# A change to a kernel

A Trainium2 kernel in raw Bass. Each change is traced through the code before it is run; then its result is given, and at the end why.

## The kernel

This version passes the check below. Parts that the changes do not touch are left out, as marked.

~~~python
import math
from contextlib import ExitStack
import numpy as np
import concourse.bass as bass
import concourse.mybir as mybir
from concourse.alu_op_type import AluOpType as ALU
P = 128
T = 512
NBLK = 16
NCH = 4
DM = 256
DI = 512
SW = 64.0
AMIN = -104.0
SMALL = {}
_at = 0
for _n, _w in (("dtb", 8), ("alog", 8), ("dcol", 4), ("lng", 4), ("lnb", 4), ("bg", 4), ("cw", 20), ("cb", 5),
               ("lnw", 8), ("lnbf", 8)):
    SMALL[_n] = (_at, _at + _w)
    _at += _w
NSMALL = _at
SETS = {"Exp": "natural_log_exp_and_others", "Ln": "natural_log_exp_and_others", "Gelu": "gelu_and_others",
        "Silu": "silu_and_others"}
SWITCH = 1.3
PLACE = {"ln1": -2.2, "conv": -1.9, "dt": -1.8, "ssm": -1.5, "yout": -1.64, "skip": -0.1, "gate": -1.1,
         "out": -0.63, "ln3": -0.95, "fc": -0.9, "proj": -0.8}
AHEAD = 4
EPS = 0.05
class Token(tuple):
    def __new__(cls, sem, value, when):
        t = tuple.__new__(cls, (sem, value))
        t.when = when
        return t
class Engine:
    def __init__(self, sem, kind):
        self.sem = sem
        self.kind = kind
        self.count = 0
        self.queue = []
        self.met = {}
        self.free_at = 0.0
        self.due = 0.0
        self.table = None
    def wait(self, *tokens):
        for t in tokens:
            if t is None:
                continue
            if isinstance(t, list):
                self.wait(*t)
                continue
            sem, value = t
            self.due = max(self.due, t.when)
            if self.met.get(id(sem), 0) >= value:
                continue
            self.met[id(sem)] = value
            self.queue.append(lambda e, sem=sem, value=value: e.wait_ge(sem, value))
# ... lines 57 to 81 left out
    def spend(self, name, args, kw):
        self.free_at = max(self.free_at, self.due) + self.guess(name, args, kw)
        self.due = 0.0
        return self.free_at + (0.2 if self.kind == "PE" else 0.08)
    def do(self, waits, name, *args, **kw):
        self.wait(*waits)
        if self.kind == "ACT":
            self.load(args[2].name)
        self.count += 1
        sem = self.sem
        method = {
            "matmul": lambda e: e.matmul(*args, **kw), "transpose": lambda e: e.transpose(*args, **kw),
            "activation": lambda e: e.activation(*args, **kw),
            "tensor_tensor": lambda e: e.tensor_tensor(*args, **kw),
            "tensor_scalar": lambda e: e.tensor_scalar(*args, **kw),
            "scalar_tensor_tensor": lambda e: e.scalar_tensor_tensor(*args, **kw),
            "tensor_copy": lambda e: e.tensor_copy(*args, **kw), "memset": lambda e: e.memset(*args, **kw),
            "bn_stats": lambda e: e.bn_stats(*args, **kw), "bn_aggr": lambda e: e.bn_aggr(*args, **kw),
        }[name]
        self.queue.append(lambda e: method(e).then_inc(sem, 1))
        return Token(sem, self.count, self.spend(name, args, kw))
    def holds(self, func):
        if func == "Tanh":
            return self.table in ("gelu_and_others", "silu_and_others")
        return func not in SETS or self.table == SETS[func]
    def load(self, func):
        if not self.holds(func):
            name = SETS.get(func, "silu_and_others")
            self.table = name
            self.free_at += SWITCH
            self.queue.append(lambda e: e.preload_act_table_set(name))
    def quiet(self, name, *args, **kw):
        self.spend(name, args, kw)
        if name == "matmul":
            self.queue.append(lambda e: e.matmul(*args, **kw))
        else:
            self.queue.append(lambda e: e.transpose(*args, **kw))
    def dma(self, waits, sem, value, out, in_, transpose=False):
        self.wait(*waits)
        self.free_at = max(self.free_at, self.due) + (1.3 if transpose else 0.7)
        self.due = 0.0
        if transpose:
            self.queue.append(lambda e: e.dma_start(out, in_, transpose=True).then_inc(sem, 16))
        else:
            self.queue.append(lambda e: e.dma_start(out, in_).then_inc(sem, 16))
        return Token(sem, value, self.free_at + 2.0)
class Need:
    def __init__(self, engine, *keys, banks=0, func=None, lock=None):
        self.engine = engine
        self.keys = keys
        self.banks = banks
        self.func = func
        self.lock = lock
def build(nc, x_d, small_d, const_d, c16_d, lnw_d, win_d, wg_d, wout_d, wfc_d, wpj_d, out_d):
    f32 = mybir.dt.float32
    f16 = mybir.dt.float16
    ACT = mybir.ActivationFunctionType
    ctx = ExitStack()
    with ctx:
        def sb(name, shape, dt=f32):
            return ctx.enter_context(nc.sbuf_tensor(name, shape, dt))
        def sem(name):
            return ctx.enter_context(nc.semaphore(name))
        PE, V, A, G, SP = (Engine(sem(n), k) for n, k in (("s_pe", "PE"), ("s_dve", "DVE"), ("s_act", "ACT"),
# ... lines 146 to 157 left out
        const = sb("const", [P, 3 * P + 2])
        ident, smask, rep = const[:, 0:P], const[:, P:2 * P], const[64:80, 2 * P:3 * P]
        ul = sb("ul", [P, 2, P], f16)
        upto, after = ul[:, 0, :], ul[:, 1, :]
        ones16 = sb("ones16", [P, P], f16)[:, :]
        def sm(n):
            return small[:, SMALL[n][0]:SMALL[n][1]]
        NIN = 1024 + 512 + 48 + 8
# ... lines 166 to 176 left out
        gam = sb("gam", [P, 4])
        mhalf = sb("mhalf", [P, NCH])
        x = sb("x", [P, NCH, DM])
        x2 = sb("x2", [P, 2, NCH, DM])
        xnT = sb("xnT", [P, 3, 2, NCH, 2, P], f16)
        x3T = sb("x3T", [P, 2, NCH, 2, P], f16)
        cat = sb("cat", [P, 2, 4, T], f16)
        caty = sb("caty", [P, 2, 4, T], f16)
        xbuf = sb("xbuf", [P, 5, T + 3])
        cv = sb("cv", [P, 2, 5, T])
        sz = sb("sz", [P, 2, T])
        tg = sb("tg", [P, 2, T])
        Xd = sb("Xd", [P, NCH, T])
        EM = sb("EM", [P, 2, 8, P])
        segR = sb("segR", [P, 2, 8, P], f16)
        segL = sb("segL", [P, 2, P], f16)
        pick = sb("pick", [P, NCH, 8, 16], f16)
        ec = sb("ec", [P, T])
        dec = sb("dec", [P, NCH])
        yT = sb("yT", [P, 4, T])
        yhl = sb("yhl", [P, 2, 4, T], f16)
        th = sb("th", [P, T])
        yf = yT
        crest = th[:, 0:P]
        ch1, ch2 = (th[:, P + 64 * n:P + 64 * n + 64].bitcast(f16) for n in range(2))
        BE = th[:, :].rearrange("p (c e n) -> p c e n", c=NCH, e=8)
        bum = th[:, :].rearrange("p (c f) -> p c f", c=NCH)
        h = sb("h", [P, 2, 1024])
        hn = sb("hn", [P, 2, 1024])
        hb = sb("hb", [P, 2, 1024], f16)
        hT = sb("hT", [P, 2, 2, 8, P], f16)
        st1 = sb("st1", [P, NCH, 6])
        mv1 = sb("mv1", [P, NCH, 2])
        rs1 = sb("rs1", [P, NCH])
        st3 = sb("st3", [P, NCH, 6])
        mv3 = sb("mv3", [P, NCH, 2])
        rs3 = sb("rs3", [P, NCH])
        sty = sb("sty", [P, NCH, 6])
        mvy = sb("mvy", [P, NCH, 2])
        rsy = sb("rsy", [P, NCH])
        nmy = sb("nmy", [P, NCH])
        hsum = sb("hsum", [P, NCH, 2])
        hmu = sb("hmu", [P, NCH])
        hvar = sb("hvar", [P, NCH])
        hsq = sb("hsq", [P, 1024], f16)
        rsh = sb("rsh", [P, NCH])
        u = sb("u", [P, 2, NCH, 8])
        dtt = sb("dtt", [P, 5, NCH, 8])
        dtv = sb("dtv", [P, 2, NCH, 8])
        ahl = sb("ahl", [P, 2, 2, NCH, 32], f16)
        esuf = sb("esuf", [P, NCH, 8])
        Gm = sb("Gm", [P, NCH, P])
        S = sb("S", [P, 5, P])
        banks = [ctx.enter_context(nc.psum_tensor(f"bank{n}", [P, T], f32)) for n in range(8)]
        free = [(b, None) for b in banks]
        dn = {}
        locked = set()
        def when(t):
            return 0.0 if t is None else max([when(q) for q in t] + [0.0]) if isinstance(t, list) else t.when
        def take():
            return free.pop(min(range(len(free)), key=lambda k: when(free[k][1])))
        def give(bank, token):
            free.append((bank, token))
        def old(name, n):
            return dn[name, n] if n >= 0 else None
        def start_of(need):
            t = need.engine.free_at
            for k in need.keys:
                if not isinstance(k[1], tuple) and k[1] < 0:
                    continue
                if k not in dn:
                    return None
                t = max(t, when(dn[k]))
            if need.banks:
                if len(free) < need.banks:
                    return None
                t = max(t, sorted(when(f) for _, f in free)[need.banks - 1])
            if need.lock and need.lock in locked:
                return None
            if need.func and not A.holds(need.func):
                t += SWITCH
            return t
        x_v = x_d.rearrange("b (i c p) d -> (b i) p c d", c=NCH, p=P)
        out_v = out_d.rearrange("b (i c p) d -> (b i) p c d", c=NCH, p=P)
        def load_x(i, free_t=None):
            dn["x", i] = SP.dma([free_t], s_x, 16 * (i + 1), x[:, :, :], x_v[i])
        load_x(0)
        tc = SP.dma([], s_w[0], 16, const[:, :], const_d[:, 0:3 * P + 2])
        ulf = Gm[:, 2:4, :]
        tu = SP.dma([], s_w[7], 16, ulf, const_d[:, 3 * P + 2:5 * P + 2].rearrange("p (a b) -> p a b", a=2))
        ts = SP.dma([], s_w[1], 16, small[:, :], small_d)
        wst = [h[:, :, :].rearrange("p c f -> p (c f)")[:, 0:NIN], yT[:, :, :].rearrange("p c f -> p (c f)")[:, 0:NIN]]
        for n, (lo, hi) in enumerate(((XS0, NIN), (0, XS0))):
            for k in range(2):
                tw = SP.dma([], s_w[2 + 6 * n], 16 * (k + 1), wst[k][:, lo:hi], win_d[k * P:(k + 1) * P, lo:hi])
            dn["wst", n] = tw
        wgs, wos = Xd[:, :, :], EM[:, :, :, :].rearrange("p a e t -> p (a e t)").rearrange("p (k n) -> p k n", k=8)
        wfs = hT[:, :, :, :, :].rearrange("p n a f t -> p (n a f t)").bitcast(f32)
        wps = cat[:, :, :, :].rearrange("p a f t -> p (a f t)").bitcast(f32)
        junk = caty[:, :, :, :].rearrange("p a f t -> p (a f t)").bitcast(f32)
        ones = tg[:, 0, 0:P]
        t_ones = V.do([], "memset", ones, 1.0)
        t_ones = V.do([], "memset", ones16, 1.0)
        t_mh = V.do([], "memset", mhalf[:, :], -0.5)
        t_ul = V.do([tu], "tensor_copy", ul[:, :, :], ulf)
        t_cw = V.do([ts], "tensor_scalar", cws[:, :, :], sm("cw").rearrange("p (j k) -> p j k", j=5), 1.0 / SW, None,
                    ALU.mult)
        t_bg = V.do([ts], "tensor_scalar", bgh[:, :], sm("bg"), 0.5, None, ALU.mult)
        def rsqrt(waits, dst, var):
            v = V.do(waits, "tensor_scalar", dst, var, 1e-5, None, ALU.add)
            return G.do([v, t_mh], "tensor_tensor", dst, dst, mhalf[:, 0:dst.shape[1]], ALU.pow)
        def loads():
            for n in range(2):
                SP.dma([], s_k, 16 * (3 * n + 1), ahl[:, n, :, :, :],
                       c16_d[:, 0:256].rearrange("p (q c r) -> p q c r", q=2, c=NCH))
                SP.dma([], s_k, 16 * (3 * n + 2), segR[:, n, :, :],
                       c16_d[:, 256:1280].rearrange("p (e t) -> p e t", e=8))
                dn["tk", 0] = SP.dma([], s_k, 16 * (3 * n + 3), pick[:, 2 * n:2 * n + 2, :, :],
                                     c16_d[:, 1280 + 256 * n:1536 + 256 * n].rearrange("p (c e m) -> p c e m", c=2, e=8))
            yield Need(SP, ("xnT", 0))
            dn["twg", 0] = SP.dma([], s_w[3], 16, wgs, wg_d.rearrange("(k p) n -> p k n", p=P))
            dn["two", 0] = SP.dma([], s_w[4], 16, wos, wout_d.rearrange("(k p) n -> p k n", p=P))
            yield Need(SP, ("xnT", 1))
            dn["twf", 0] = SP.dma([], s_w[5], 16, wfs.rearrange("p (k n) -> p k n", k=2),
                                  wfc_d.rearrange("(k p) n -> p k n", p=P))
            dn["twp", 0] = SP.dma([], s_w[6], 16, wps.rearrange("p (k n) -> p k n", k=8),
                                  wpj_d.rearrange("(k p) n -> p k n", p=P))
            dn["tl", 0] = SP.dma([], s_k2, 16, lnwb[:, :], lnw_d)
        def prep_win():
            for n, (lo, hi), key in ((0, (XS0, NIN), "win"), (1, (0, XS0), "win0")):
                yield Need(A, ("wst", n))
                for k in range(2):
                    a = A.do([dn["wst", n]], "activation", win[:, 0, k, lo:hi], wst[k][:, lo:hi], ACT.Copy, scale=SW)
                    v = V.do([a], "scalar_tensor_tensor", win[:, 1, k, lo:hi], wst[k][:, lo:hi], SW,
                             win[:, 0, k, lo:hi], ALU.mult, ALU.subtract)
                dn[key, 0] = v
                if n == 0:
                    yield Need(A)
                    a = A.do([ts], "activation", aneg[:, :], sm("alog"), ACT.Exp)
                    dn["an", 0] = V.do([a], "tensor_scalar", aneg[:, :], aneg[:, :], -1.0, None, ALU.mult)
        def prep_rest():
            yield Need(A, ("win0", 0), ("xs", 0), ("twg", 0))
            a1 = A.do([dn["twg", 0]], "activation", wg[:, 0, :, :], wgs, ACT.Copy, scale=SW)
            dn["wg", 0] = V.do([a1], "scalar_tensor_tensor", wg[:, 1, :, :].rearrange("p k n -> p (k n)"),
                               wgs.rearrange("p k n -> p (k n)"), SW, wg[:, 0, :, :].rearrange("p k n -> p (k n)"),
                               ALU.mult, ALU.subtract)
            for half, s in ((0, SW), (1, SW / 2)):
                yield Need(A, ("two", 0))
                k0 = 4 * half
                a1 = A.do([dn["two", 0]], "activation", wout[:, 0, k0:k0 + 4, :], wos[:, k0:k0 + 4, :], ACT.Copy, scale=s)
                v = V.do([a1], "scalar_tensor_tensor",
                         wout[:, 1, k0:k0 + 4, :].rearrange("p k n -> p (k n)"),
                         wos[:, k0:k0 + 4, :].rearrange("p k n -> p (k n)"), s,
# ... lines 330 to 335 left out
            dn["gam", 0] = a2
            yield Need(PE, ("gam", 0), banks=1)
            b, f = take()
            m = PE.do([a1, a2, t_ones, f], "matmul", b[:, 0:2], ones, gam[:, 0:2], start=True, stop=True)
            dn["ones", 0] = m
            v = V.do([m], "tensor_scalar", gam[:, 2:4], b[:, 0:2], 1.0 / 262144.0, 1e-6, ALU.mult, ALU.add)
            v = V.do([v], "tensor_scalar", gam[:, 2:4], gam[:, 2:4], 0.5, None, ALU.mult)
            v = V.do([v], "tensor_scalar", gam[:, 0:2], gam[:, 2:4], -1.0, None, ALU.mult)
            give(b, v)
            neg = junk
            for n, (src, dst) in enumerate(((wfs, wfc[:, :, :].rearrange("p k n -> p (k n)")),
                                            (wps, wpj[:, :, :].rearrange("p k n -> p (k n)")))):
                yield Need(V)
                below = V.do([v, a2], "tensor_scalar", neg, src, gam[:, n:n + 1], None, ALU.is_lt)
                v = V.do([below], "scalar_tensor_tensor", dst, src, gam[:, 2 + n:3 + n], neg, ALU.is_gt, ALU.subtract)
            for n in range(2):
                yield Need(PE, ("win0", 0), banks=1)
                b, f = take()
                PE.wait(v, t_ul, f)
                for k in range(2):
                    m = PE.do([], "matmul", b[:, :], ones16, wfc[:, k, n * T:(n + 1) * T], start=(k == 0), stop=(k == 1))
                dn["csum", n] = m
                yield Need(V, ("csum", n))
                for k in range(2):
                    w = V.do([m, v], "scalar_tensor_tensor", wfc[:, k, n * T:(n + 1) * T], b[:, :], -1.0 / DM,
                             wfc[:, k, n * T:(n + 1) * T], ALU.mult, ALU.add)
                give(b, w)
            v = w
            dn["wq", 0] = v
            bhl = hT[:, 0]
            bsrc = sm("lnbf").unsqueeze(2).broadcast_to([P, 8, P])
            yield Need(V)
            v1 = V.do([v], "tensor_copy", bhl[:, 0], bsrc)
            v2 = V.do([v1], "tensor_tensor", bhl[:, 1], bsrc, bhl[:, 0], ALU.subtract)
            dn["bhl", 0] = v2
            yield Need(PE, ("bhl", 0), banks=1)
            b, f = take()
            PE.wait(v1, v2, f)
            for k in range(8):
                for part in range(2):
                    m = PE.do([], "matmul", b[:, 0:DM], bhl[:, part, k, :], wpj[:, k, :],
                              start=(k == 0 and part == 0), stop=(k == 7 and part == 1))
            dn["r0", 0] = V.do([m], "tensor_copy", r0[:, :], b[:, 0:DM])
            give(b, dn["r0", 0])
            dn["r0_mm", 0] = m
        def three(b_ap, lhs, rhs, waits, ks):
            PE.wait(*waits)
            seq = [(k, q) for k in ks for q in ((0, 0), (0, 1), (1, 0))]
            for n, (k, (p, q)) in enumerate(seq):
                if n + 1 < len(seq):
                    PE.quiet("matmul", b_ap, lhs(p, k), rhs(q, k), start=(n == 0), stop=False)
                else:
                    m = PE.do([], "matmul", b_ap, lhs(p, k), rhs(q, k), start=False, stop=True)
            return m
        def hilo_T(a_waits, src, dst, sems, count, done, war):
            yield Need(A, *a_waits, ("hb_free0", 0), *war, lock="hb")
            locked.add("hb")
            ready = [old(*k) for k in war]
            a = A.do([dn[k] for k in a_waits] + [dn["hb_free0", 0]], "activation", hb[:, 0, :], src, ACT.Copy)
            dn["hb", done] = a
            yield Need(SP, ("hb", done))
            t_hi = SP.dma([a] + ready, sems[0], 16 * count, dst[0], hb[:, 0, :], transpose=True)
            yield Need(V, ("hb", done), ("hb_free1", 0))
            v = V.do([a, dn["hb_free1", 0]], "tensor_tensor", hb[:, 1, :], src, hb[:, 0, :], ALU.subtract)
            dn["split", done] = v
            dn["hb_free0", 0] = [t_hi, v]
            yield Need(SP, ("split", done))
            t_lo = SP.dma([v] + ready, sems[1], 16 * count, dst[1], hb[:, 1, :], transpose=True)
            dn["hb_free1", 0] = t_lo
            locked.remove("hb")
            dn[done] = [t_hi, t_lo]
        dn["hb_free0", 0] = dn["hb_free1", 0] = None
        def stats(src, waits, st, mv, rs, war):
            for c in range(NCH):
                b1 = V.do(waits, "bn_stats", st[:, c, :], src[:, c, :])
            for c in range(NCH):
                b2 = V.do([b1], "bn_aggr", mv[:, c, :], st[:, c, :])
            return rsqrt([b2, war], rs[:, :], mv[:, :, 1])
# ... lines 414 to 426 left out
        def conv(i):
            xt, xb = xnT[:, i % 3], xbuf
            yield Need(PE, ("xnT", i), ("win", 0), ("u_read", i - 2), banks=1)
            b, f = take()
            for c in range(NCH):
                m = three(b[:, 8 * c:8 * c + 8], lambda p, k: xt[:, p, c, k, :],
# ... lines 433 to 435 left out
            dn["u", i] = V.do([m, old("u_read", i - 2)], "scalar_tensor_tensor", u[:, i % 2, :, :],
                              b[:, 0:32].rearrange("p (c e) -> p c e", c=NCH), 1.0 / SW,
                              sm("dtb").unsqueeze(1).broadcast_to([P, NCH, 8]), ALU.mult, ALU.add)
            give(b, dn["u", i])
            yield Need(V, ("xs_v", i - 1))
            for js, w in ((slice(0, 4), P), (slice(4, 5), 48)):
                if i % 2 == 0:
                    halo = V.do([old("xs_v", i - 1)], "memset", xbuf[0:w, js, 0:3], 0.0)
# ... lines 444 to 475 left out
        def silu(i):
            cs = cv[:, i % 2]
            yield Need(A, ("conv4", i), ("bb_read", i - 1), func="Silu")
            A.do([dn["conv4", i], old("bb_read", i - 1)], "activation", xbuf[64:80, 4, 3:T + 3], cs[0:16, 4, :], ACT.Silu)
            dn["ct", i] = A.do([old("cd_read", i - 2)], "activation", cs[64:80, 4, :], cs[32:48, 4, :], ACT.Silu)
            for g in range(2):
                yield Need(A, ("cj", 5 * i + 2 * g), ("cj", 5 * i + 2 * g + 1), func="Silu")
                dn["xs", i] = A.do([dn["cj", 5 * i + 2 * g], dn["cj", 5 * i + 2 * g + 1]], "activation",
                                   cs[:, 2 * g:2 * g + 2, :], cs[:, 2 * g:2 * g + 2, :], ACT.Silu)
            dn["xs_all", i] = dn["xs", i]
        def dt_chain(i):
# ... lines 487 to 500 left out
            v3 = V.do([a1, old("Xd_all", i - 2)], "scalar_tensor_tensor", dt, ui, 0.0, l_, ALU.max, ALU.add)
# ... lines 502 to 509 left out
            dn["a", i] = V.do([v5], "tensor_tensor", thrice[1], src, thrice[0], ALU.subtract)
            yield Need(PE, ("a", i), ("S_done", i - 1), banks=1)
            b, f = take()
            PE.wait(f, dn["a", i], t_ul, dn["tk", 0])
            for c in range(NCH):
                for q in range(2):
                    m = PE.do([], "matmul", b[32 * c:32 * c + 32, 0:P], ahl[:, i % 2, q, c, :], upto,
                              start=(q == 0), stop=(q == 1), skip_group_check=True)
            dn["cum", i] = m
            yield Need(A, ("cum", i))
            dn["h1", i] = h1 = A.do([m, old("S_done", i - 1)], "activation", ch1, b[:, 0:P], ACT.Copy)
            yield Need(V, ("h1", i))
            v1 = V.do([h1, tc], "scalar_tensor_tensor", crest, ch1, const[:, 3 * P:3 * P + 1], b[:, 0:P],
                      ALU.mult, ALU.subtract)
            give(b, v1)
            dn["v1", i] = v1
            yield Need(A, ("v1", i))
# ... lines 527 to 529 left out
            dn["L", i] = V.do([h2] + free_L, "scalar_tensor_tensor", segL[:, i % 2, :], ch2,
                              const[:, 3 * P + 1:3 * P + 2], crest, ALU.mult, ALU.add)
            for c in range(NCH):
                dn["R", i] = SP.dma([dn["L", i]] + free_L, s_seg[i % 2],
                                    16 * (NCH * (i // 2) + c + 1), segR[32 * c:32 * c + 3, i % 2, :, :],
                                    segL[32 * c + 3:32 * c + 27, i % 2, :])
        def chunk(c):
            return slice(c * P, (c + 1) * P)
        def inputs(i):
            cs, dt = cv[:, i % 2], dtv[:, i % 2]
            if i == 0:
                yield Need(V, ("wg", 0))
            for c in range(NCH):
                yield Need(PE, ("xs_all", i), ("dt", i), ("Xd_read", i - 1), ("st_mm", i - 1), banks=1)
                b, f = take()
                PE.wait(f, dn["xs_all", i], tc)
                for j in range(4):
                    m = PE.do([], "transpose", b[:, j * P:(j + 1) * P], cs[:, j, chunk(c)], ident)
                dn["X_mm", 4 * i + c] = m
                yield Need(V, ("X_mm", 4 * i + c))
                dn["X", 4 * i + c] = V.do([m, dn["dt", i], old("Xd_read", i - 1), old("st_mm", i - 1), dn["wg", 0]], "tensor_tensor",
                                          Xd[:, c, :].rearrange("p (e q) -> p e q", e=8),
                                          b[:, :].rearrange("p (e q) -> p e q", e=8),
                                          dt[:, c, :].unsqueeze(2).broadcast_to([P, 8, 64]), ALU.mult)
                give(b, dn["X", 4 * i + c])
            dn["Xd_all", i] = dn["X", 4 * i + 3]
            dn["cv_t", i] = m
        def decay(i):
            cs, ct, bb = cv[:, i % 2], cv[64:80, i % 2, 4, :], xbuf[64:80, 4, 3:T + 3]
            if i % 2 == 0:
                yield Need(V, ("car", i - 1))
                dn["S", 4 * i] = V.do([old("car", i - 1)], "memset", S[:, (4 * i) % 5, :], 0.0)
            yield Need(PE, ("L", i), ("car", i - 1), banks=1, func="Exp")
            b, f = take()
            PE.wait(dn["L", i], f, dn["tk", 0])
            for c in range(NCH):
                m = PE.do([], "matmul", b[:, chunk(c)], pick[:, c, :, :], segL[:, i % 2, :], start=True, stop=True)
            dn["ec_mm", i] = m
            yield Need(A, ("ec_mm", i), func="Exp")
            dn["ec", i] = A.do([m, old("car", i - 1)], "activation", ec[:, :], b[:, :], ACT.Exp)
            give(b, dn["ec", i])
            yield Need(PE, ("a", i), ("be", i - 1), banks=1, func="Exp")
            b, f = take()
            PE.wait(f, t_ul)
            for q in range(2):
                m = PE.do([dn["a", i]], "matmul", b[:, 0:32].rearrange("p (c e) -> p c e", c=NCH), after,
# ... lines 576 to 578 left out
            dn["es", i] = A.do([m, old("be", i - 1)], "activation", esuf[:, :, :].rearrange("p c e -> p (c e)"),
                               b[:, 0:32], ACT.Exp)
            give(b, dn["es", i])
            yield Need(PE, ("ct", i), ("S_done", i - 1), banks=1)
            b, f = take()
            m = PE.do([dn["ct", i], f, tc], "matmul", b[:, :], rep, ct, start=True, stop=True)
            dn["rep_mm", i] = m
            yield Need(V, ("rep_mm", i), ("ec", i))
            v = V.do([dn["ec", i], old("S_done", i - 1)], "tensor_copy", dec[:, :],
                     ec[:, :].rearrange("p (c t) -> p c t", c=NCH)[:, :, P - 1])
            dn["ce", i] = V.do([m, v], "tensor_tensor", ec[:, :], b[:, :], ec[:, :], ALU.mult)
            give(b, dn["ce", i])
            yield Need(PE, ("es", i), ("S_done", i - 1), ("L", i), banks=1)
            b, f = take()
            PE.wait(f)
            for c in range(NCH):
                m = PE.do([dn["ct", i]], "transpose", b[:, 16 * c:16 * c + 16], bb[:, chunk(c)], ident[64:80, 64:80])
            dn["be_mm", i] = m
            yield Need(V, ("be_mm", i))
            dn["be", i] = V.do([m, dn["es", i], old("S_done", i - 1), dn["L", i]], "tensor_tensor", BE[:, :, :, :],
                               b[:, 0:64].rearrange("p (c n) -> p c n", c=NCH).unsqueeze(2).broadcast_to([P, NCH, 8, 16]),
                               esuf[:, :, :].unsqueeze(3).broadcast_to([P, NCH, 8, 16]), ALU.mult)
            give(b, dn["be", i])
            yield Need(PE, ("ct", i), ("EM_all", i - 1), banks=1)
            b, f = take()
            PE.wait(f)
            for c in range(NCH):
                m = PE.do([], "matmul", b[:, chunk(c)], bb[:, chunk(c)], ct[:, chunk(c)], start=True, stop=True)
            dn["bb_read", i] = m
            dn["cd_read", i] = m
            yield Need(V, ("bb_read", i))
            dn["Gm", i] = V.do([m, old("EM_all", i - 1), t_ul], "tensor_tensor", Gm[:, :, :],
                               b[:, :].rearrange("p (c t) -> p c t", c=NCH),
                               upto.unsqueeze(1).broadcast_to([P, NCH, P]), ALU.mult)
            give(b, dn["Gm", i])
        def states(i):
            yield Need(PE, ("Xd_all", i), ("be", i), banks=1)
            b, f = take()
            PE.wait(f, dn["Xd_all", i], dn["be", i])
            for c in range(NCH):
                for j in range(4):
                    m = PE.do([], "matmul", b[32 * j:32 * j + 32, chunk(c)],
                              BE[:, c, 2 * j:2 * j + 2, :].rearrange("p e n -> p (e n)"),
                              Xd[:, c, j * P:(j + 1) * P], start=True, stop=True)
            dn["st_mm", i] = m
            yield Need(V, ("st_mm", i))
            v = V.do([m, tc], "tensor_tensor", bum, b[:, :].rearrange("p (c f) -> p c f", c=NCH),
                     smask.unsqueeze(1).broadcast_to([P, NCH, P]), ALU.mult)
            give(b, v)
            dn["bum", i] = v
            yield Need(V, ("bum", i), ("S", 4 * i), ("ce", i), ("car", i - 1))
            for c in range(NCH):
                at = 4 * i + c
                v = V.do([v, dn["S", at], dn["ce", i], old("car", i - 1)], "scalar_tensor_tensor",
                         S[:, (at + 1) % 5, :], S[:, at % 5, :], dec[:, c:c + 1], bum[:, c, :], ALU.mult, ALU.add)
                dn["S", at + 1] = v
            dn["S_done", i] = v
        def mix(i):
            for c in range(NCH):
                at = 4 * i + c
                em = EM[:, c % 2]
                yield Need(PE, ("R", i), ("wout", 0), ("own", at - 2), banks=2, func="Exp")
                seg = []
                for half in range(2):
                    b, f = take()
                    PE.wait(f, dn["R", i], dn["L", i])
                    m = PE.do([], "matmul", b[:, :], segL[32 * c:32 * c + 27, i % 2, :],
                              segR[32 * c:32 * c + 27, i % 2, 4 * half:4 * half + 4, :].rearrange("p e t -> p (e t)"),
                              start=True, stop=True)
                    seg.append((b, m))
                dn["seg", at] = m
                yield Need(A, ("seg", at), func="Exp")
                for half, (b, m) in enumerate(seg):
                    a = A.do([m, old("own", at - 2), dn["wout", 0]], "activation",
                             em[:, 4 * half:4 * half + 4, :].rearrange("p e t -> p (e t)"), b[:, :], ACT.Exp)
                    give(b, a)
                dn["E", at] = a
                yield Need(V, ("E", at), ("Gm", i))
                dn["EM", at] = V.do([a, dn["Gm", i]], "scalar_tensor_tensor", em, em, 1.0,
                                    Gm[:, c, :].unsqueeze(1).broadcast_to([P, 8, P]), ALU.min, ALU.mult)
            dn["L_read", i] = m
            dn["EM_all", i] = dn["EM", at]
        def yout(i):
            yield Need(PE, ("EM", 4 * i), ("ce", i), ("S_done", i), banks=4)
            hold = [take() for _ in range(4)]
            PE.wait(dn["ce", i], dn["S_done", i], *[f for _, f in hold])
            for c in range(NCH):
                for j in range(4):
                    m = PE.do([], "matmul", hold[j][0][:, chunk(c)], S[32 * j:32 * j + 32, (4 * i + c) % 5, :],
                              ec[32 * j:32 * j + 32, chunk(c)], start=(c == 0), stop=False, skip_group_check=True)
            dn["car", i] = m
            for c in range(NCH):
                at, em = 4 * i + c, EM[:, c % 2]
                yield Need(PE, ("EM", at))
                PE.wait(dn["EM", at], dn["car", i])
                for j in range(4):
                    for e in range(2):
                        m = PE.do([], "matmul", hold[j][0][64 * e:64 * e + 64, chunk(c)],
                                  Xd[:, c, j * P + 64 * e:j * P + 64 * e + 64], em[:, 2 * j + e, :],
                                  start=False, stop=True, skip_group_check=True)
                dn["own", at] = m
            dn["Xd_read", i] = [m, dn["car", i]]
            yield Need(V, ("own", at), ("yf_read", 4 * i - 1))
            for j in range(4):
                v = V.do([m, dn["xs_all", i], old("yf_read", 4 * i - 1)], "scalar_tensor_tensor", yT[:, j, :],
                         cv[:, i % 2, j, :], sm("dcol")[:, j:j + 1], hold[j][0][:, :], ALU.mult, ALU.add)
                give(hold[j][0], v)
            dn["yT", i] = v
            dn["cv_read", i] = [v, dn["cv_t", i]]
            for c in range(NCH):
                at, cc = 4 * i + c, chunk(c)
                yield Need(PE, ("yT", i), banks=1)
                b, f = take()
                PE.wait(f)
                for j in range(4):
                    m = PE.do([v], "transpose", b[:, j * P:(j + 1) * P], yT[:, j, cc], ident)
                dn["yT_read", at] = m
                yield Need(V, ("yT_read", at), ("yn", at - 4))
                v = V.do([m], "bn_stats", sty[:, c, :], b[:, :])
                v = V.do([v], "bn_aggr", mvy[:, c, :], sty[:, c, :])
                n = V.do([v, old("yn", at - 4)], "tensor_scalar", nmy[:, c:c + 1], mvy[:, c, 0:1], -1.0, None, ALU.mult)
                r = rsqrt([v, old("yn", at - 4)], rsy[:, c:c + 1], mvy[:, c, 1:2])
                dn["rsy", at] = G.do([n, r], "tensor_tensor", nmy[:, c:c + 1], nmy[:, c:c + 1], rsy[:, c:c + 1],
                                     ALU.mult)
                yield Need(A, ("rsy", at))
                dn["yn", at] = A.do([dn["rsy", at], dn["yT_read", at]], "activation", yT[:, :, cc],
                                    b[:, :].rearrange("p (j t) -> p j t", j=4), ACT.Identity, scale=rsy[:, c:c + 1],
                                    bias=nmy[:, c:c + 1])
                give(b, dn["yn", at])
            for j in range(4):
                yield Need(PE, ("yn", 4 * i + 3), ("gate_read", i - 1), banks=1)
                b, f = take()
                PE.wait(f, dn["yn", 4 * i + 3])
                for c in range(NCH):
                    m = PE.do([], "transpose", b[:, c * P:(c + 1) * P], yT[:, j, chunk(c)], ident)
                dn["yt_mm", 4 * i + j] = m
                yield Need(A, ("yt_mm", 4 * i + j))
                a = A.do([m], "activation", yf[:, j, :], b[:, :], ACT.Identity,
                         scale=sm("lng")[:, j:j + 1], bias=sm("lnb")[:, j:j + 1])
                give(b, a)
                a = A.do([a, old("gate_read", i - 1)], "activation", yhl[:, 0, j, :], yf[:, j, :], ACT.Copy)
                dn["yhi", 4 * i + j] = a
                yield Need(V, ("yhi", 4 * i + j))
                v = V.do([a, old("gate_read", i - 1)], "tensor_tensor", yhl[:, 1, j, :], yf[:, j, :], yhl[:, 0, j, :],
                         ALU.subtract)
            dn["y", i] = v
        def gate(i):
            for g in range(4):
                at = 4 * i + g
                yield Need(PE, ("y", i), ("wg", 0), ("glo", at - 2), ("ones", 0), banks=1, func="Tanh")
                b, f = take()
                m = three(b[:, :], lambda p, k: wg[:, p, k, g * P:(g + 1) * P], lambda q, k: yhl[:, q, k, :],
                          [f, dn["y", i], dn["wg", 0]], range(4))
                dn["g_mm", at] = m
                yield Need(A, ("g_mm", at), func="Tanh")
                tt = tg[:, g % 2, :]
                dn["tanh", at] = a = A.do([m, old("glo", at - 2), t_bg, dn["ones", 0]], "activation", tt, b[:, :],
                                          ACT.Tanh, scale=0.5 / SW, bias=bgh[:, g:g + 1])
                give(b, a)
                yield Need(V, ("tanh", at))
                dn["yf_read", at] = V.do([a, dn["y", i]], "scalar_tensor_tensor", tt, tt, 1.0, yf[:, g, :],
                                         ALU.add, ALU.mult)
                yield Need(A, ("yf_read", at), ("cat_read", i - 1), ("wq", 0))
                a = A.do([dn["yf_read", at], old("cat_read", i - 1), dn["wq", 0]], "activation", caty[:, 0, g, :], tt,
                         ACT.Copy)
                dn["glo", at] = G.do([a, old("cat_read", i - 1)], "tensor_tensor", caty[:, 1, g, :], tt,
                                     caty[:, 0, g, :], ALU.subtract)
            dn["gate_read", i] = m
        def skip(i):
            xt = xnT[:, i % 3]
            for j in range(4):
                at = 4 * i + j
                s = sz[:, j % 2, :]
                yield Need(PE, ("xnT", i), ("win0", 0), ("clo", at - 2), banks=1, func="Silu")
                b, f = take()
                m = three(b[:, :], lambda p, k: win[:, p, k, j * P:(j + 1) * P], lambda q, k: xt[:, q, :, k, :],
                          [dn["xnT", i], dn["win0", 0], f], range(2))
                dn["z_mm", at] = m
                yield Need(A, ("z_mm", at), func="Silu")
                a = A.do([m, old("clo", at - 2)], "activation", s, b[:, :], ACT.Silu, scale=1.0 / SW)
                give(b, a)
                yield Need(PE, ("xnT", i), banks=1)
                b, f = take()
                m = three(b[:, :], lambda p, k: win[:, p, k, DI + j * P:DI + (j + 1) * P],
                          lambda q, k: xt[:, q, :, k, :], [f], range(2))
                dn["x0_mm", at] = m
                yield Need(V, ("x0_mm", at))
                v = V.do([m, a], "scalar_tensor_tensor", s, b[:, :], 1.0 / SW, s, ALU.mult, ALU.mult)
                give(b, v)
                dn["sx", at] = v
                yield Need(A, ("sx", at), ("cat_read", i - 1), ("wq", 0))
# ... lines 770 to 773 left out
        def out(i):
            yield Need(SP, ("x2_read", i - 2))
            t_res = SP.dma([old("x2_read", i - 2)], s_r[i % 2], 16 * (i // 2 + 1), x2[:, i % 2, :, :], x_v[i])
            for c in range(NCH):
                def lhs(p, k):
                    t = cat[:, p, k, :] if k < 4 else caty[:, p, k - 4, :]
                    return t[:, c * P:(c + 1) * P]
                yield Need(PE, *[(n, 4 * i + q) for n in ("clo", "glo") for q in (2, 3)], ("wout", 0), banks=1)
                b, f = take()
                m = three(b[:, 0:DM], lhs, lambda q, k: wout[:, q, k, :],
                          [f, dn["wout", 0]] + [dn[n, 4 * i + q] for n in ("clo", "glo") for q in (2, 3)], range(8))
                dn["o_mm", 4 * i + c] = m
                yield Need(V, ("o_mm", 4 * i + c))
                v = V.do([m, t_res], "scalar_tensor_tensor", x2[:, i % 2, c, :], b[:, 0:DM], 1.0 / SW,
                         x2[:, i % 2, c, :], ALU.mult, ALU.add)
                give(b, v)
            dn["cat_read", i] = m
            dn["x2", i] = v
        def turn3(i):
            yield from hilo_T([("x2", i)], x2[:, i % 2].rearrange("p c d -> p (c d)"),
                              [x3T[:, q, :, :, :].rearrange("p c k t -> p (c k) t") for q in range(2)], s_x3, i + 1,
                              ("x3T", i), [("fc_read", i - 1)])
        def ln3(i):
            xi = x2[:, i % 2]
            yield Need(V, ("x2", i), ("gelu", 4 * i - 1))
            dn["rs3", i] = stats(xi, [dn["x2", i]], st3, mv3, rs3, old("gelu", 4 * i - 1))
            yield Need(G, ("split", ("x3T", i)), ("rs3", i), ("r0", 0))
            dn["r", i] = [G.do([dn["split", ("x3T", i)], dn["rs3", i], dn["r0", 0]], "tensor_tensor",
                               xi[:, 2 * g:2 * g + 2, :], xi[:, 2 * g:2 * g + 2, :],
                               r0[:, :].unsqueeze(1).broadcast_to([P, 2, DM]), ALU.add) for g in range(2)]
        def fc(i):
            for c in range(NCH):
                buf, at = c % 2, 4 * i + c
                acts = []
                for n in range(2):
                    yield Need(PE, ("x3T", i), ("wq", 0), ("h_read", at - 2), banks=1, func="Gelu")
                    b, f = take()
                    PE.wait(f, dn["x3T", i], dn["wq", 0])
                    for k in range(2):
                        for p in range(2):
# ... lines 814 to 817 left out
                    a = A.do([m, old("h_read", at - 2), dn["rs3", i]], "activation", h[:, buf, n * T:(n + 1) * T],
                             b[:, :], ACT.Gelu, scale=rs3[:, c:c + 1], accum_out=hsum[:, c, n:n + 1])
                    give(b, a)
                    acts.append(a)
                dn["gelu", at] = a
                yield Need(V, ("gelu", at), ("tl", 0))
                mu = V.do([acts], "tensor_scalar", hmu[:, c:c + 1], hsum[:, c, 0:1], hsum[:, c, 1:2], 1.0 / 1024, ALU.add,
                          ALU.mult)
                dn["mu", at] = mu
# ... lines 827 to 834 left out
                v = V.do([dn["sq", at], old("vo", at - 4)], "tensor_scalar", rsh[:, c:c + 1], hvar[:, c:c + 1],
                         1.0 / 1024, 1e-5, ALU.mult, ALU.add)
                dn["rsh", at] = G.do([v, t_mh], "tensor_tensor", rsh[:, c:c + 1], rsh[:, c:c + 1], mhalf[:, 0:1], ALU.pow)
                yield from hilo_T([("hn", at)], hn[:, buf, :], [hT[:, buf, q, :, :] for q in range(2)], s_ht[buf],
# ... lines 839 to 841 left out
        def proj(i):
            xi = x2[:, i % 2]
            ends = []
            for c in range(NCH):
                buf, at = c % 2, 4 * i + c
                yield Need(PE, ("hT", at), ("r", i), banks=1)
                b, f = take()
                PE.wait(f, dn["hT", at])
                for k in range(8):
                    for p in range(2):
# ... lines 852 to 855 left out
                v = V.do([m, dn["r", i], dn["rsh", at]], "scalar_tensor_tensor", xi[:, c, :], b[:, 0:DM],
                         rsh[:, c:c + 1], xi[:, c, :], ALU.mult, ALU.add)
                dn["vo", at] = v
                give(b, v)
            dn["x2_read", i] = SP.dma([v], s_o[i % 2], 16 * (i // 2 + 1), out_v[i], xi)
            dn["done", i] = True
        TASKS = (("ln1", ln1), ("conv", conv), ("conv", silu), ("dt", dt_chain), ("ssm", inputs), ("ssm", decay),
                 ("ssm", states), ("ssm", mix), ("yout", yout), ("gate", gate), ("skip", skip), ("out", out),
                 ("ln3", turn3), ("ln3", ln3), ("fc", fc), ("proj", proj))
        live = []
        def spawn(place, gen):
            need = next(gen, None)
            if need is not None:
                live.append([place, len(live), gen, need])
# ... lines 870 to 872 left out
        at = 0
        while live or at < NBLK:
# ... lines 875 to 882 left out
            if entry[3] is None:
                live.remove(entry)
        SP.wait(dn["x2_read", NBLK - 2], dn["x2_read", NBLK - 1])
        block = ctx.enter_context(nc.Block())
        @block.sync
        def _(eng):
            for q in SP.queue:
                q(eng)
        @block.gpsimd
        def _(eng):
            for q in G.queue:
                q(eng)
        @block.scalar
        def _(eng):
            for q in A.queue:
                q(eng)
        @block.vector
        def _(eng):
            for q in V.queue:
                q(eng)
        @block.tensor
        def _(eng):
            for q in PE.queue:
                q(eng)
def kernel(**inputs):
# ... lines 908 to 911 left out
    def cols(v, k):
        return np.ascontiguousarray(v.reshape(k, P).T)
    def spread(v):
        return np.broadcast_to(v, (P, v.shape[0]))
# ... lines 916 to 929 left out
        np.eye(P, dtype=f), ((r[:, None] // 16) % 2 == r[None, :] // 64).astype(f),
# ... lines 931 to 933 left out
    one = np.zeros((P, 2, NCH, 32), np.float16)
# ... lines 935 to 950 left out
    args = [nc.dram_tensor("in_" + n, v.shape, mybir.dt.from_np(v.dtype), kind="ExternalInput").ap()
            for n, v in arrays.items()]
    out = nc.dram_tensor("out_y", (8, 1024, DM), mybir.dt.float32, kind="ExternalOutput").ap()
# ... lines 954 to 957 left out
~~~

## The check

Each version is built for the chip and then run in the instruction-level simulator with its race detector on. The run must end, and the outputs must be finite and agree with the reference within bounds. A version can fail by a data race, a semaphore race, a deadlock, NaN or inf, wrong values, a read of memory that it has not written, or a refusal by the build. The simulator fills memory that was never written with NaN and refuses most reads of bytes that still belong to an earlier tile. The race detector takes semaphore waits and drains, with what follows from them, as order. Queue order serves between TensorE's matmuls and transposes, except in the row-tile case below; on another engine it does not order a compute instruction's write after an earlier compute instruction's read, whatever the distance. It also counts as data races, when nothing orders them, two engines on one PSUM bank and 32-partition quadrant, reads included; two matmuls from different row tiles of one tiling mode into one bank and quadrant; and two Pool instructions in which different Q7 cores both read or both write the same 16 partitions, the cores being counted from each operand's start partition. A wait on an engine's compute instruction covers its earlier compute instructions. Most reads of SBUF or PSUM bytes last written under another tensor's name are refused, padding included.

## Change 1, to the kernel above

~~~diff
--- before.py
+++ after.py
@@ -219,6 +219,7 @@
         hmu = sb("hmu", [P, NCH])
         hvar = sb("hvar", [P, NCH])
         hsq = sb("hsq", [P, 1024], f16)
+        dD = sb("dD", [P, 4, P])
         rsh = sb("rsh", [P, NCH])
         u = sb("u", [P, 2, NCH, 8])
         dtt = sb("dtt", [P, 5, NCH, 8])
@@ -281,6 +282,8 @@
         t_ul = V.do([tu], "tensor_copy", ul[:, :, :], ulf)
         t_cw = V.do([ts], "tensor_scalar", cws[:, :, :], sm("cw").rearrange("p (j k) -> p j k", j=5), 1.0 / SW, None,
                     ALU.mult)
+        for j in range(4):
+            dn["dD", 0] = G.do([ts, tc], "tensor_scalar", dD[:, j, :], ident, sm("dcol")[:, j:j + 1], None, ALU.mult)
         t_bg = V.do([ts], "tensor_scalar", bgh[:, :], sm("bg"), 0.5, None, ALU.mult)
         def rsqrt(waits, dst, var):
             v = V.do(waits, "tensor_scalar", dst, var, 1e-5, None, ALU.add)
@@ -659,49 +662,36 @@
             dn["L_read", i] = m
             dn["EM_all", i] = dn["EM", at]
         def yout(i):
-            yield Need(PE, ("EM", 4 * i), ("ce", i), ("S_done", i), banks=4)
-            hold = [take() for _ in range(4)]
-            PE.wait(dn["ce", i], dn["S_done", i], *[f for _, f in hold])
-            for c in range(NCH):
+            for c in range(NCH):
+                at, cc, em = 4 * i + c, chunk(c), EM[:, c % 2]
+                yield Need(PE, ("ce", i), ("S", at), ("xs_all", i), ("EM", at - 1), ("dD", 0), banks=1)
+                b, f = take()
+                PE.wait(f, dn["ce", i], dn["S", at], dn["xs_all", i], dn["dD", 0])
                 for j in range(4):
-                    m = PE.do([], "matmul", hold[j][0][:, chunk(c)], S[32 * j:32 * j + 32, (4 * i + c) % 5, :],
-                              ec[32 * j:32 * j + 32, chunk(c)], start=(c == 0), stop=False, skip_group_check=True)
-            dn["car", i] = m
-            for c in range(NCH):
-                at, em = 4 * i + c, EM[:, c % 2]
-                yield Need(PE, ("EM", at))
-                PE.wait(dn["EM", at], dn["car", i])
-                for j in range(4):
-                    for e in range(2):
-                        m = PE.do([], "matmul", hold[j][0][64 * e:64 * e + 64, chunk(c)],
-                                  Xd[:, c, j * P + 64 * e:j * P + 64 * e + 64], em[:, 2 * j + e, :],
-                                  start=False, stop=True, skip_group_check=True)
+                    js = slice(j * P, (j + 1) * P)
+                    m = PE.do([], "matmul", b[:, js], ec[32 * j:32 * j + 32, cc], S[32 * j:32 * j + 32, at % 5, :],
+                              start=(j == 0), stop=False, skip_group_check=True)
+                    PE.do([], "matmul", b[:, js], cv[:, i % 2, j, cc], dD[:, j, :], start=False, stop=False,
+                          skip_group_check=True)
+                dn["car", i] = m
+                yield Need(PE, ("EM", at), ("Xd_all", i))
+                PE.wait(dn["EM", at], dn["Xd_all", i])
+                for e in range(8):
+                    m = PE.do([], "matmul", b[:, 64 * e:64 * e + 64], em[:, e, :], Xd[:, c, 64 * e:64 * e + 64],
+                              start=False, stop=True, skip_group_check=True)
                 dn["own", at] = m
-            dn["Xd_read", i] = [m, dn["car", i]]
-            yield Need(V, ("own", at), ("yf_read", 4 * i - 1))
-            for j in range(4):
-                v = V.do([m, dn["xs_all", i], old("yf_read", 4 * i - 1)], "scalar_tensor_tensor", yT[:, j, :],
-                         cv[:, i % 2, j, :], sm("dcol")[:, j:j + 1], hold[j][0][:, :], ALU.mult, ALU.add)
-                give(hold[j][0], v)
-            dn["yT", i] = v
-            dn["cv_read", i] = [v, dn["cv_t", i]]
-            for c in range(NCH):
-                at, cc = 4 * i + c, chunk(c)
-                yield Need(PE, ("yT", i), banks=1)
-                b, f = take()
-                PE.wait(f)
-                for j in range(4):
-                    m = PE.do([v], "transpose", b[:, j * P:(j + 1) * P], yT[:, j, cc], ident)
-                dn["yT_read", at] = m
-                yield Need(V, ("yT_read", at), ("yn", at - 4))
+                if c == NCH - 1:
+                    dn["Xd_read", i] = m
+                    dn["cv_read", i] = m
+                yield Need(V, ("own", at), ("yn", at - 4))
                 v = V.do([m], "bn_stats", sty[:, c, :], b[:, :])
                 v = V.do([v], "bn_aggr", mvy[:, c, :], sty[:, c, :])
                 n = V.do([v, old("yn", at - 4)], "tensor_scalar", nmy[:, c:c + 1], mvy[:, c, 0:1], -1.0, None, ALU.mult)
                 r = rsqrt([v, old("yn", at - 4)], rsy[:, c:c + 1], mvy[:, c, 1:2])
                 dn["rsy", at] = G.do([n, r], "tensor_tensor", nmy[:, c:c + 1], nmy[:, c:c + 1], rsy[:, c:c + 1],
                                      ALU.mult)
-                yield Need(A, ("rsy", at))
-                dn["yn", at] = A.do([dn["rsy", at], dn["yT_read", at]], "activation", yT[:, :, cc],
+                yield Need(A, ("rsy", at), ("yf_read", 4 * i - 1))
+                dn["yn", at] = A.do([dn["rsy", at], m, old("yf_read", 4 * i - 1)], "activation", yT[:, :, cc],
                                     b[:, :].rearrange("p (j t) -> p j t", j=4), ACT.Identity, scale=rsy[:, c:c + 1],
                                     bias=nmy[:, c:c + 1])
                 give(b, dn["yn", at])
~~~

### Trace

1. The diff, hunk by hunk.
 - A buffer `dD`, [P, 4, P] f32, 2 KiB per partition, is added.
 - Four Pool `tensor_scalar` calls fill `dD` from `ident` and `sm("dcol")`, waiting on `ts` and `tc`.
 - `yout` goes from four held banks and two passes over c to one bank per chunk c. Matmul operands are swapped so that the result is [t, channel]. The D skip term becomes a matmul of `cv` with `dD`. The first transposes and the `yT` write by V go away. `dn["car", i]`, `dn["Xd_read", i]` and `dn["cv_read", i]` move into the chunk loop. The wait on `yf_read` moves to the ACT write of `yT`.

2. Space. The printed buffers come to about 167,000 bytes. Weights whose shapes can be inferred add about 39,000, and `lnwb` is not printed. Even at 4 KiB for it, adding 2048 lands near 211,900 of about 212,800 bytes. Some declarations are left out, so the total cannot be formed; nothing printed exceeds the limit.

3. `dD` itself. Each operand is in SBUF on 128 partitions, so each Q7 core writes its own 16 and Pool touches no PSUM. `ident` is covered by `tc` and `dcol` by `ts`. PE reads `dD` after `PE.wait(... dn["dD", 0])`, the token of the fourth instruction, which covers the earlier three.

4. Algebra. Old: out[p, t] = sum over r of S[r, p] ec[r, t]. New: `ec[32 * j:32 * j + 32, cc]` is stationary and `S[...]` is moving, giving out[t, p] with the same sum. `em[:, e, :]` against `Xd[:, c, 64 * e:...]` gives [t, 64] for head e; old head 2j+e sat at column j*128+64e, the same columns. `cv[:, j, cc]` against diagonal `dD[:, j, :]` gives cv times dcol, transposed. All operands are f32. The values agree.

5. PSUM bits. For j=0, `start=True` clears the bits of the whole bank over four quadrants and writes columns 0-127. For j=1..3 the first write finds clear bits and overwrites; the `cv` matmul and the head matmuls then add. One bank is 512 f32 columns, so the output fits.

6. Row tiles. The S matmuls for j=0..3 have K=32 at partitions 0, 32, 64 and 96, which are four row tiles, and now all write one bank and all its quadrants. The old code gave each j its own bank. Is that a collision? Between each two comes a K=128 matmul into the same bank using all row groups. The Trainium skill's tensor engine page says matmuls start and complete in program order, while its PSUM page warns that different row tiles cannot be in one bank at once. With a full-height matmul between them, overlap of tile j and tile j+1 is unlikely; whether the detector counts that as separation is not settled by printed text. This stays a lesser doubt.

7. Reads of `b` after the heads. `bn_stats` waits on `m`. The ACT write of `yT` waits on `dn["rsy", at]`, which follows V's reads through `n`, `r` and Pool, and on `m`. So V and ACT do not meet in the bank, and `give(b, dn["yn", at])` covers the next taker.

8. `yT` reuse. For i=1 the ACT write waits on `yf_read` 3, the last V read of `yf`. ACT's own copy to `yhl` is covered since V waited on `yhi` before that. The transposes of block 0 precede the `yf` writes through `A.do([m], ...)`. For i=0 the staging `wst[1]` was read by V earlier than the `bn_stats` that leads to `rsy`. This is ordered.

9. `Xd_read` and `cv_read`. Both are set only under `if c == NCH - 1`, to the last head matmul, which on PE follows every `cv`, `Xd` and transpose read of block i. Key and token are both late enough.

10. `car`. The line `dn["car", i] = m` stands in the chunk loop with no such guard. In the old code it was set once, after all sixteen S/ec matmuls. Now the key appears at c=0 with the token of chunk 0's fourth S matmul, and changes at c=1, 2, 3. Does any consumer act on the key as soon as it appears? `start_of` tests `if k not in dn: return None`, and after that uses whatever token is stored. So at c=0 `("car", i)` no longer holds back any task that needs it, while `yout(i)` is parked at `yield Need(PE, ("EM", at), ("Xd_all", i))`.

11. Consumer one: `decay(i+1)` writes `ec` with `A.do([m, old("car", i - 1)], ... ec[:, :] ...)`. For i=0: `yout(0)` c=0 issues and car(0) covers chunk 0 only. Chunks 1, 2 and 3 must each wait for EM(0), EM(1), EM(2) before their ec reads. Each EM takes two seg matmuls, two Exp passes over 512 columns and one V pass over 1024 elements, and EM(2) also waits on `("own", 0)`. Meanwhile `dt_chain(1)` is released by S_done(0) and makes L(1), after which `decay(1)` is free to issue. If it does so before c=3, ACT overwrites all of `ec` holding a `car` wait that may cover chunk 0 alone, and for its reads of `ec[32 * j:..., 384:512]` chunk 3's own `PE.wait` names only ce(0). If ACT's write is queued after E(2), the two accesses likely have no order; if before, PE's earlier wait on EM(2) puts chunk 3's reads after the overwrite, and the values are wrong. The wait on `ec_mm` helps only if that matmul is queued after chunk 3.

12. Consumer two: for even i, `decay(i)` opens with `yield Need(V, ("car", i - 1))` and a memset of `S[:, (4 * i) % 5, :]`, with no other need. Take i=2: slot 8 % 5 = 3. `yout(1)` c=0 needs only ce(1), S at 4, xs_all(1), EM(3) and dD, no longer S_done(1). In `decay(1)` ce precedes be, and `states(1)` needs be, so car(1) can exist before `states(1)` writes its own at=7 step into that same slot 3. Then the memset is lost and block 2 starts from the old batch's state. That would be wrong values.

13. Consumer three: `states(i+1)` writes slots 4i+5..4i+8 mod 5, which are slots 4i..4i+3, exactly those read by chunks 0..3 of block i. Its guard is again `old("car", i - 1)`, the possibly early token. It has the same shape of fault, on V against PE.

14. Does the scheduler's spawning rule keep these tasks apart? Those lines are left out. `AHEAD = 4` and the pipelined places suggest several blocks are live together, and the selection by `start_of` has no knowledge that car is partial. Any block of sixteen meeting the overlap suffices.

15. Deadlock and banks: `yout` now holds one bank rather than four, and `mix` needs two of eight. Nothing waits on itself: S at 4i comes from block i-1, and EM(at) needs own(at-2).

16. Weighing. Algebra, PSUM bits, `yT`, `dD`, `Xd_read` and `cv_read` close. The early `car` key can leave writes of `ec` and `S` by ACT and V unordered with later chunks' PE reads, and it is likely to be met in a pipelined schedule. Row tiles sharing a bank point to the same class. The memset in step 12 would give wrong values, but the detector would probably report an unordered access first. The forecast is a data race, with a pass possible only if the list schedule never places the next block's decay or states inside the chunk loop.

Verdict before the run: it fails with a data race (chance of passing: 21 in 100).

### Result

The version failed with a data race.

~~~text
PsumBankConflict: PSUM bank conflict (core 0): PE WRITE(bank4) and the earlier PE WRITE(bank4) both use PSUM bank 4, partitions 0-31, and nothing orders them: the earlier instruction is PE instruction #106 and engine PE is only synchronized with PE instructions through #97. PSUM collision: two Tensor Engine matmuls from different row tiles (stationary operands at SBUF partitions 0 and 32, tiling mode 32x128) write the same PSUM bank quadrant (partitions 0-127 and 0-127) without ordering. The PE array runs different row tiles of one tiling mode concurrently; on trn2 this is NRT error 1004 (PSUM_COLLISION) at 4 or more fp32 columns per matmul and silently wrong sums at 1-2 columns.
Prior Instruction I-8008 :  PE Matmult wait:S[s_pool]>=4 out=[dt.float32@bank4_set:[[512, 128], [1, 128]]] in=[dt.float32@S_set:[[640, 32], [1, 128]], dt.float32@ec_set:[[512, 32], [1, 128]]] start_tensor_calc=True stop_tensor_calc=False tile_size=(32, 128) tile_position=(0, 0)  update:S[s_pe]++1
Current Instruction I-8010 :  PE Matmult out=[dt.float32@bank4_set+128:[[512, 128], [1, 128]]] in=[dt.float32@S_set+20480:[[640, 32], [1, 128]], dt.float32@ec_set+16384:[[512, 32], [1, 128]]] start_tensor_calc=False stop_tensor_calc=False tile_size=(32, 128) tile_position=(32, 0)  update:S[s_pe]++1
~~~

## Trying a fix

Step 6 found this fault and left it as a lesser doubt: PE #106 (I-8008, `S`/`ec` row tile 0) and I-8010 (row tile 32) both write bank 4, while PE is synchronized only through #97. The full-height matmul between them gives no order that the checker counts. A repair can supply a PE semaphore wait between row tiles; steps 10 to 13 also require a complete `car`.

~~~diff
--- before.py
+++ after.py
@@ -562,5 +562,5 @@
             if i % 2 == 0:
                 yield Need(V, ("car", i - 1))
-                dn["S", 4 * i] = V.do([old("car", i - 1)], "memset", S[:, (4 * i) % 5, :], 0.0)
+                dn["S", 4 * i] = V.do([old("car", i - 1), old("S_done", i - 1)], "memset", S[:, (4 * i) % 5, :], 0.0)
             yield Need(PE, ("L", i), ("car", i - 1), banks=1, func="Exp")
             b, f = take()
@@ -668,11 +668,13 @@
                 b, f = take()
                 PE.wait(f, dn["ce", i], dn["S", at], dn["xs_all", i], dn["dD", 0])
+                m = None
                 for j in range(4):
                     js = slice(j * P, (j + 1) * P)
-                    m = PE.do([], "matmul", b[:, js], ec[32 * j:32 * j + 32, cc], S[32 * j:32 * j + 32, at % 5, :],
-                              start=(j == 0), stop=False, skip_group_check=True)
-                    PE.do([], "matmul", b[:, js], cv[:, i % 2, j, cc], dD[:, j, :], start=False, stop=False,
-                          skip_group_check=True)
-                dn["car", i] = m
+                    PE.do([m], "matmul", b[:, js], ec[32 * j:32 * j + 32, cc], S[32 * j:32 * j + 32, at % 5, :],
+                          start=(j == 0), stop=False, skip_group_check=True)
+                    m = PE.do([], "matmul", b[:, js], cv[:, i % 2, j, cc], dD[:, j, :], start=False, stop=False,
+                              skip_group_check=True)
+                if c == NCH - 1:
+                    dn["car", i] = m
                 yield Need(PE, ("EM", at), ("Xd_all", i))
                 PE.wait(dn["EM", at], dn["Xd_all", i])
~~~

In each chunk, each row tile after the first now waits for the preceding `cv` matmul, whose count also covers the previous row tile. `car` appears only after chunk 3, so `ec` and `S` are reused after all four chunks, and the memset also waits for `S_done`. No bytes are added and the operands stay the same. What remains is a second hidden race or a scheduling cycle through left-out lines; the printed needs show none, so a pass is likelier. Chance of passing: 80 in 100.

The patched version passed the check.

The pass bears out the waits between row tiles. They order exactly the pair that the message reports, and each chunk's four `ec`/`S` matmuls can no longer overlap one another. No run tested the `car` guard or the added `S_done` wait alone, and the patched version was not run on a chip. The cause's "steps 10 to 13 also require a complete `car`" is false for step 13: the wait on `Xd_read` already orders the `S` writes of `states(i+1)`.

## Why change 1 failed

The check text decides the case: queue order serves between TensorE's matmuls and transposes, "except in the row-tile case below". The Trainium skill's PSUM page also says that different row tiles may not access one bank at once. In the passing kernel, `hold[j][0]` gave each row tile its own bank.

Harm on a chip is unclear: that page measured the collision for overlapping row tiles, and whether the full-height matmul prevents the overlap is open.

The trace in hindsight. The trace reached its outcome mainly by another cause, the early `car` key of steps 10 to 13. Step 6 found the real pair but is false in "not settled by printed text" (the check says "except in the row-tile case below"). Its "overlap of tile j and tile j+1 is unlikely" is unsupported rather than disproved.

Step 16 is false in "a pass possible only if the list schedule never places the next block's decay or states inside the chunk loop": the row tiles are unordered on any schedule, already in the first chunk.

Step 13 is false: `states(i+1)` on V waits for `st_mm`, whose PE wait on `Xd_all` follows V's wait on `Xd_read`, set only after the last chunk, so its `S` writes come after every chunk's reads. Step 16 repeats the error where it calls writes of `S` unordered with later chunks' PE reads.

The `car` fault of steps 11 and 12, on `ec` and on the memset of `S`, was reported by no run and is likely real. The patched version lacks it: `dn["car", i] = m` now stands under `if c == NCH - 1`, and the memset also waits for `S_done`. Step 14 rested on left-out lines, and so does whether any schedule meets this fault.

Step 15 is false for even `i` in "S at 4i comes from block i-1": `decay(i)` sets that slot to zero. Its finding of no cycle stands, since the memset waits only on block i-1.

To carry over. When matmuls that contract over only part of the array's rows are regrouped, list row tile, PSUM bank and quadrants for each. Two different row tiles of one tiling mode that write one bank and quadrant need an order that rests on a semaphore wait or an explicit drain, and a full-height matmul in the queue between them does not satisfy the checker.
